# A change to a kernel

A Trainium2 kernel in raw Bass. Each change is traced through the code before it is run; then its result is given, and at the end why.

## The inputs

The reference program's inputs, by name, type and shape:

~~~text
x: float32 [625, 1024]
src: int32 [10625]
dst: int32 [10625]
edge_type_8: int32 [10625]
edge_weight: float32 [10625]
L0_gnn_W: float32 [1024, 1024]
L0_mix_Wq: float32 [1024, 1024]
L0_mix_Wk: float32 [1024, 1024]
L0_mix_Wv: float32 [1024, 1024]
L0_mix_proj: float32 [1024, 256]
L0_ffn_router_w: float32 [1024, 16]
L0_ffn_router_b: float32 [16]
L0_ffn_w_gate: float32 [16, 1024, 1408]
L0_ffn_w_up: float32 [16, 1024, 1408]
L0_ffn_w_down: float32 [16, 1408, 1024]
L0_ffn_sw_gate: float32 [1024, 1408]
L0_ffn_sw_up: float32 [1024, 1408]
L0_ffn_sw_down: float32 [1408, 1024]
L1_gnn_weight: float32 [8, 1024, 1024]
L1_gnn_root: float32 [1024, 1024]
L1_gnn_bias: float32 [1024]
L1_gnn_w_gate: float32 [2048, 1024]
L1_gnn_b_gate: float32 [1024]
L1_mix_Wqkv: float32 [1024, 3072]
L1_mix_bqkv: float32 [3072]
L1_mix_Wout: float32 [1024, 1024]
L1_mix_bout: float32 [1024]
L1_mix_omega: float32 [64, 256]
L1_ffn_w_router: float32 [1024, 8]
L1_ffn_w1: float32 [8, 1024, 64]
L1_ffn_w3: float32 [8, 1024, 64]
L1_ffn_w2: float32 [8, 64, 1024]
L1_ffn_ws1: float32 [1024, 64]
L1_ffn_ws3: float32 [1024, 64]
L1_ffn_ws2: float32 [64, 1024]
~~~

## The kernel

This version passes the check below. Parts that the changes do not touch are left out, as marked.

~~~python
import concourse.bass as bass
from concourse import mybir
ALU = mybir.AluOpType
ACT = mybir.ActivationFunctionType
F32 = mybir.dt.float32
F32R = mybir.dt.float32r
BF16 = mybir.dt.bfloat16
I32 = mybir.dt.int32
U32 = mybir.dt.uint32
U16 = mybir.dt.uint16
I16 = mybir.dt.int16
AX = mybir.AxisListType.X
N, D, T, TP = 625, 1024, 5, 125
# ... lines 14 to 16 left out
NG, GC = 32, 3
NW = NG * GC
NCB = NW // 2
NR, NH, NS = 6, 3, 6
# ... lines 21 to 33 left out
        self.name, self.sem, self.step, self.n, self.at = name, nc.alloc_semaphore(name), step, 0, {}
    def up(self, *keys):
        self.n += self.step
        for k in keys:
            self.at[k] = self.n
        return self.sem, self.step
# ... lines 40 to 50 left out
    def wait_ge(self, sig, *key):
        v = sig.n if not key else sig.at.get(key[0], 0) if self.counting else sig.at[key[0]]
        if v > self.had.get(sig.name, 0):
            self.e.wait_ge(sig.sem, v)
            self.had[sig.name] = v
class Banks:
    def __init__(self, nc):
        self.ps = nc.alloc_psum_tensor("ps", [128, 8, 512], F32)
# ... lines 59 to 61 left out
        self.next, self.held, self.group, self.need, self.outs = 0, set(), {}, {}, {}
# ... lines 63 to 65 left out
        for key, got in self.group.items():
# ... lines 67 to 71 left out
    def take(self, key, n=1, wide=1):
        got, at = [], self.next
# ... lines 74 to 87 left out
        self.group[key] = got
        return got
    def before(self, key, i=None):
        return self.need[key][i] if i is not None else [x for y in self.need[key] for x in y]
    def out(self, key, i=0, tag=None):
        self.outs.setdefault((key, i), []).append(tag)
        return self.emptied[self.group[key][i]].sem, 1
    def done(self, key, i=0, tag=None):
        return self.emptied[self.group[key][i]], (key, i, tag)
    def empty(self, key, i=0):
        return self.emptied[self.group[key][i]], ("all", key, i)
    def one(self, b, rows=128, a=0, n=512):
        return self.ps[0:rows, b, a:a + n]
# ... lines 101 to 106 left out
class Chunk:
    def __init__(self, key, src, n, region, keep=None, pool=False, raw=None, part=0, with_it=()):
        self.key, self.src, self.n, self.region, self.keep, self.pool, self.raw = key, src, n, region, keep, pool, raw
        self.part, self.with_it = part, with_it
class Weights:
# ... lines 112 to 116 left out
    def add_two(self, keys, src, n, region):
        self.add(keys[0], src, n, region, with_it=keys[1:])
        self.add(keys[1], src, n, region, part=1)
    def place_loads(self, raws, highs):
        mine = [c for c in self.all if c.region == 1]
        last_in, held, load = {}, {}, -1
        for i, c in enumerate(mine):
            if not c.part:
# ... lines 125 to 132 left out
            at = slice(c.part * c.n, (c.part + 1) * c.n)
# ... lines 134 to 154 left out
    def due(self, key, done, ahead=None):
# ... lines 156 to 161 left out
class Memory:
# ... lines 163 to 165 left out
    def at(self, name, off, n, dt=F32):
        assert off % 32 == 0 and off + n * (2 if dt in (BF16, U16, I16) else 4) <= self.size, (name, off, n)
        return self.nc.alloc_sbuf_tensor_at(name, [128, n], dt, offset=self.base + off)[:, :]
def mm(e, out, l, r, start, stop):
    return e.matmul(out, l, r, start=start, stop=stop, skip_group_check=True)
def mm3(e, outs, L, Rs, start, stop):
    k = len(outs)
    for part, (l, rp) in enumerate(((L[0], 0), (L[0], 1), (L[1], 0))):
        for i in range(k):
            ins = mm(e, outs[i], l, Rs[i][rp], start and part == 0, stop and part == 2)
    return ins
def mm_high(e, outs, L, highs, start):
    for l, first in ((L[0], start), (L[1], False)):
        for out, r in zip(outs, highs):
            mm(e, out, l, r, first, False)
def mm_low(e, outs, l, lows, stop):
    for out, r in zip(outs, lows):
        ins = mm(e, out, l, r, False, stop)
    return ins
def tt(e, out, x, y, op):
    return e.tensor_tensor(out, x, y, op)
# ... lines 187 to 196 left out
class Program:
    def __init__(self, nc, a, out):
# ... lines 199 to 208 left out
        self.ps = Banks(nc)
# ... lines 210 to 217 left out
        self.ident, self.iota = m["cst"][:, 0:128], m["cst"][:, 128:128 + NT]
# ... lines 219 to 221 left out
    def memory(self, nc):
# ... lines 223 to 232 left out
        def at(name, off, n, dt=F32):
            m[name] = M.at(name, off, n, dt)
        def pair(name, off, n):
            at(name + "_h", off, n, F32R)
            at(name + "_l", off + (n * 4 + 31) // 32 * 32, n, F32R)
        R1, R2, R3, U, W = self.oR1, self.oR2, self.oR3, self.oU, self.oW
# ... lines 239 to 284 left out
            pair(n, R1 + 20480 + i * 8000, 4 * S2)
            at(n, R1 + 20480 + i * 8000 + 4000, 4 * S2)
        pair("s5", R1 + 36480, 4 * TP)
        at("s5", R1 + 38496, 4 * TP)
        for i, n in enumerate(("s3", "s4")):
            pair(n, R3 + 16384 + i * 8000, 4 * S2)
            at(n, R3 + 16384 + i * 8000 + 4000, 4 * S2)
        places = {("B11", 0): W + 16384, ("B11", 1): W + 20480, ("T1", 0): W + 24576, ("T1", 1): W, ("T2", 0): W + 4096, ("T2", 1): W + 8192,
                  ("T4", 0): W + 12288, ("B12", 0): R3, ("B12", 1): R3 + 4096, ("B22", 0): R3 + 8192, ("B22", 1): U, ("B21", 0): U + 4096,
                  ("B21", 1): U + 8192, ("T4", 1): U + 12288}
        for (n, j), o in places.items():
            at(f"{n}_{j}", o, 1024)
            at(f"{n}_{j}_l", o, 1024, F32R)
        for j in range(2):
            at(f"T3_{j}", places["B12", j], 1024)
            at(f"T3_{j}_l", places["B12", j], 1024, F32R)
        at("vrow", U + 4096, 1024)
        at("bh0", R3 + 32384, 1024, F32R)
        at("bh2", U + 16384, 1024, F32R)
        at("csel0", R3, NCB * 128, BF16)
        at("csel1", U, NCB * 128, BF16)
        at("ohr", R3 + 12288, NW * 8, BF16)
        at("seb", R3 + 13824, NW * 4)
        at("gdst", R3 + 15360, NW, I32)
        at("ct", R3 + 36864, NW * 8)
        at("inv", R1 + 40512, T * 8)
        at("wrow", R3 + 36864, NW * 8)
        rows_at = [R3 + 20480, R3 + 24576] + [R3 + 28672, R3 + 32768] + [R1 + i * 4096 for i in range(4)]
        for i in range(2):
# ... lines 314 to 319 stand in the diff
        pair("xe1", R3 + 6272, KD * C0)
        pair("heT", R3 + 12544, FB * C0)
        at("eg", R3 + 21184, F0)
        at("sg", R3 + 32448, NT)
        at("hf", R3 + 34976, NT)
        at("rlt0", R3, NT)
        at("eo", U, 1024)
        pair("hid", U + 4096, 2 * NT)
        at("hid2_h", R1 + 37888, NT, F32R)
        at("hid2_l", R3 + 37504, NT, F32R)
        for i in range(7):
            at(f"yg{i}", R3 + i * 4096 if i < 6 else R1, 1024)
        for i, n in enumerate(("zk", "zq")):
            pair(n, U + i * 10048, 2 * NT)
        pair("kp0", R3, 1280)
        pair("qp0", R3 + 10240, 1256)
        pair("va", R3 + 20320, 1280)
        pair("kw0", R3 + 30560, 256)
        at("et0", R3 + 32608, 1280)
        at("rt", R3 + 37728, 640)
        at("oT", R1, 8 * NT)
        at("vf", R1 + 17600, 640)
        pair("kp1", R1 + 20160, 1280)
        pair("qp1", R1 + 30400, 1256)
        for k in range(KD):
            o = (R1 + 20096 if k < 4 else R3) + (k % 4) * 5056
            at(f"oh{k}", o, NT, F32R)
# ... lines 347 to 353 left out
        pair("cwT", R3 + 25152, NT)
        at("sel", R3 + 30208, NF1 * 128, F32R)
        at("cwa", U, T * 128)
        at("sa", U + 2560, NT)
        for i in range(3):
            at(f"ga{i}", U + (5120, 10240, 12800)[i], NT)
        at("rlt1", U + 15360, NT)
        at("self", U + 7680, NF1 * 128)
        o = [self.oS]
        def small(name, n, dt=F32):
            at(name, o[0], n, dt)
            o[0] += (n * (2 if dt == BF16 else 4) + 31) // 32 * 32
        def spair(name, n):
            small(name + "_h", n, F32R)
            small(name + "_l", n, F32R)
        small("cst", 128 + NT)
        at("tri", R2 + 27232, 128)
        S0 = o[0]
        small("zrow", 128)
        small("ones", 128, F32R)
        small("trib", 128, BF16)
        small("oneb", 128, BF16)
        at("gh2", o[0], D, F32R)
        spair("om", 512)
        for i in range(NR):
            at(f"gr{i}", rows_at[2 + i], D)
            at(f"gl{i}", rows_at[2 + i], D, F32R)
        B = o[0]
# ... lines 382 to 388 stand in the diff
        at("se", B, NW * 4)
        pair("sw", B + 1984, NW)
        at("off", B + 2752, NG, I32)
        at("n32", B + 2880, T, I32)
        at("widx", B + 3040, EC, I32)
        at("idx", B + 3392, EC, I32)
        at("dat2", B + 3744, EC * 4)
        S1 = o[0]
        for n in ("srcf", "dstf", "typf", "w", "bk", "blk"):
            small(n, EC)
        small("dat", EC * 4)
        small("gblk", NG)
        small("goff", NG, I32)
        at("ei", R2 + 27776, 3 * EC, I32)
        for n in ("kvf0", "kvf1"):
            at(n, S1, 256)
            S1 += 1024
        at("cs", S1 - 2048, NW * 8)
        at("kw1_h", S0, 256, F32R)
        at("kw1_l", S1, 256, F32R)
        assert S1 + 1024 <= o[0]
        small("bcol", 7 * 8)
        small("st", T * 12)
        small("mv", T * 2)
        small("r0", T)
        small("r1", T)
        small("r2", T)
        small("nrm", T)
        small("shift", T)
        for i, (n, dt) in enumerate((("gidx", I32), ("gtl", F32), ("gw", F32))):
# ... lines 419 to 426 left out
        for n in ("vs", "sl", "pos", "wi", "sd", "sg_", "sdp"):
# ... lines 428 to 433 left out
    def s(self, name):
        if name not in self.sigs:
            self.sigs[name] = Sig(self.nc, name)
        return self.sigs[name]
# ... lines 438 to 442 left out
    def weights(self):
# ... lines 444 to 506 left out
        for h in range(2):
            for part in (1, 0):
                for i in range(4):
                    if (h, part, i) == (1, 0, 3):
                        W.add(("zgate", h, part, i), a["gate"][part, h, i], 1024, 3, keep=(m["zgp_h"], m["zgp_l"]))
                    else:
                        W.add(("zgate", h, part, i), a["gate"][part, h, i], 1024, 3)
# ... lines 514 to 602 left out
    def sync(self, e):
# ... lines 604 to 611 left out
        for c in self.W.all:
# ... lines 613 to 630 left out
            if c.part:
# ... lines 632 to 663 left out
    def a_high(self, q, key, ahead=None):
# ... lines 665 to 669 left out
    def a_place(self, q, c):
        if c.over:
            q.wait_ge(self.s("product"), c.over.key)
        elif c.key in (("rw1", 0), ("zgate", 1, 0, 3)):
            q.wait_ge(self.s("x_with"), ("bg", T - 1))
        elif c.key == ("w1", 0):
            q.wait_ge(self.s("summed"), (NW - 1, 1))
# ... lines 677 to 685 left out
    def v_low(self, q, key, ahead=None):
# ... lines 687 to 709 left out
    def t_first(self, q, L, keys):
        outs = {key: self.t_pair(q, key) for key in keys}
        for i in range(2):
            q.wait_ge(*self.ps.done(("ln", L, (2, T - 1)[i]), 1, "low"))
            both, _ = self.t_chunk(q, keys[0])
            for k in range(KD):
                for j in range(2):
                    ins = mm(q.e, outs[keys[0]][i], both[:, k * 128:(k + 1) * 128], self.Tk(k)[i][j], k == 0 and j == 0, k == KD - 1 and j == 1)
# ... lines 718 to 728 left out
    def t_trn(self, q, key, name="T"):
# ... lines 730 to 736 left out
        group = (name, *more, h)
# ... lines 738 to 748 left out
        group = (name, *more, h)
# ... lines 750 to 776 left out
        self.ps.held = set()
# ... lines 778 to 782 left out
    def v_add_x(self, q, group, h, stats=None):
# ... lines 784 to 807 left out
        self.ps.held = set(self.ps.take("Wk", 4))
# ... lines 809 to 815 left out
        self.ps.held = set()
    def t_feature(self, q, n, o):
        e, m, ps = q.e, self.m, self.ps
# ... lines 819 to 830 left out
    def t_count(self, q, name, nb, scan):
        e, m, ps = q.e, self.m, self.ps
# ... lines 833 to 838 left out
        mm(e, ps.one(b, TP, 0, nb), m["trib"][0:TP, 0:TP], tot, True, True)
        mm(e, ps.one(b, TP, 64, nb), m["oneb"][0:TP, 0:TP], tot, True, True).then_inc(*self.s("sort_sums").up(name))
# ... lines 841 to 874 left out
    def v_features(self, q):
# ... lines 876 to 894 left out
        stt(e, dat[:, :, 0], blk, -float(TP), srcf, ALU.mult, ALU.add)
# ... lines 896 to 907 left out
        end, base = self.v_ends(q, "weighted", T, 128 * GC, "wssc")
# ... lines 909 to 921 left out
        self.v_groups(q, end, m["o2"][0:1, 0:NG], m["off"][0:1, :], NT, "off")
    def v_buckets(self, q, nb, bucket, soh):
        q.wait_ge(self.s("sorted"))
        tt(q.e, self.m[soh][0:TP, :].rearrange("p (b c) -> p b c", b=nb), self.iota[0:TP, 0:nb].unsqueeze(2).to_broadcast([TP, nb, EC]),
           bucket.unsqueeze(1).to_broadcast([TP, nb, EC]), ALU.is_equal).then_inc(*self.s("sorted").up())
    def v_rank(self, q, name, a, b, soh, ssc):
        c = slice(a * EC, b * EC)
        q.wait_ge(self.s("sorted"))
        q.e.tensor_tensor_scan(self.m[ssc][0:TP, c], self.m["oneb"][0:TP, 0:1].to_broadcast([TP, (b - a) * EC]), self.m[soh][0:TP, c],
                               0.0, ALU.mult, ALU.add).then_inc(*self.s("sorted").up((name, "scan")))
    def v_ends(self, q, name, nb, size, scan):
        e, m, ps, S = q.e, self.m, self.ps, self.s("sorted")
        nch, end, base, n32, one, had = (m[n][0:TP, i:i + nb] for n, i in (("lg", 0), ("lg", nb), ("pr", 0), ("n32", 0), ("o1", 0), ("o2", 0)))
        group = ("counts", name)
        b = ps.group[group][0]
        before, total = ps.one(b, TP, 0, nb), ps.one(b, TP, 64, nb)
# ... lines 938 to 950 left out
        ts(e, nch, nch, 1.0, 1.0 / size, ALU.max, ALU.mult).then_inc(*S.up())
# ... lines 952 to 956 left out
        e.tensor_tensor_scan(end, one, nch, 0.0, ALU.mult, ALU.add).then_inc(*S.up())
# ... lines 958 to 960 left out
        ts(e, nch, nch, float(size), -1.0, ALU.mult, ALU.add).then_inc(*S.up())
# ... lines 962 to 964 left out
    def v_groups(self, q, end, at, off, unit, key):
        e, S = q.e, self.s("sorted")
        iota = self.iota[0:at.shape[0], 0:NG]
        end = end[0:at.shape[0], :]
        q.wait_ge(S)
        ts(e, at, iota, end[:, 0:1], None, ALU.is_ge).then_inc(*S.up())
        for b in range(1, T - 1):
            q.wait_ge(S)
            stt(e, at, iota, end[:, b:b + 1], at, ALU.is_ge, ALU.add).then_inc(*S.up())
        q.wait_ge(S)
        ts(e, off, at[0:1, :], float(unit), None, ALU.mult).then_inc(*S.up(key))
    def v_placed(self, q, name, a, b, base):
# ... lines 977 to 981 left out
        tt(e, st, of(ssc), base[:, a:b].unsqueeze(2).to_broadcast([TP, b - a, EC]), ALU.add).then_inc(*S.up())
        q.wait_ge(S)
        tt(e, st, st, of(soh), ALU.mult).then_inc(*S.up())
# ... lines 985 to 988 left out
    def v_index(self, q, pos, tmp, nch, idx, key):
# ... lines 990 to 992 left out
        ts(e, idx, pos, 1.0 / 128, 1.0 / 256 - 0.5, ALU.mult, ALU.add).then_inc(*S.up())
# ... lines 994 to 996 left out
        stt(e, pos, tmp, -128.0, pos, ALU.mult, ALU.add).then_inc(*S.up())
        q.wait_ge(S)
        stt(e, pos, pos, float(nch), tmp, ALU.mult, ALU.add).then_inc(*S.up())
        q.wait_ge(S)
        e.tensor_copy(idx, pos).then_inc(*S.up(key))
    def v_sort(self, q, step):
# ... lines 1003 to 1015 left out
        if step == 2:
            stt(e, dat[:, :, 0], typf, float(N), srcf, ALU.mult, ALU.add).then_inc(*S.up())
            stt(e, dat[:, :, 1], blk, -float(TP), dstf, ALU.mult, ALU.add).then_inc(*S.up())
            e.tensor_copy(dat[:, :, 2], dstf).then_inc(*S.up())
            e.tensor_copy(dat[:, :, 3], typf).then_inc(*S.up("dat2"))
        if step == 3:
            self.ends = self.v_ends(q, "related", T, 128 * GC, "ssc")
# ... lines 1023 to 1030 left out
    def p_sort(self, q):
# ... lines 1032 to 1040 left out
        for c in range(EC):
            if c == 30:
                e.dma_start(self.d_edges.rearrange("(p c) f -> p (c f)", p=128), m["none"]).then_inc(*self.landed("no_edges").up(1))
            to = bass.IndirectOffsetOnAxis(ap=m["widx"][0:TP, c:c + 1].bitcast(U32), axis=0)
            e.indirect_dma_start(self.d_wedges, to, m["dat"][0:TP, 4 * c:4 * c + 4], None).then_inc(*self.landed("weighted_edges").up(c))
# ... lines 1046 to 1048 left out
    def p_scatter(self, q, part):
        q.wait_ge(self.s("sorted"), "goff")
        for c in range(part * 10, min(part * 10 + 10, EC)):
            to = bass.IndirectOffsetOnAxis(ap=self.m["idx"][0:TP, c:c + 1].bitcast(U32), axis=0)
            q.e.indirect_dma_start(self.d_edges, to, self.m["dat2"][0:TP, 4 * c:4 * c + 4], None).then_inc(*self.landed("edges").up(c))
# ... lines 1054 to 1067 left out
        e, ps = q.e, self.ps
        buf, _ = self.layernorm_of(L)
        key = ("ln", L, t)
# ... lines 1071 to 1085 left out
    def a_normalize(self, q, L, t):
        m = self.m
        q.wait_ge(self.s("deviation"), (L, "shift", 3 if L and t > 2 else 0))
        q.e.activation(self.layernorm_of(L)[0][t], rows(self.x, T)[:, t, :], ACT.Identity, bias=m["shift"][0:TP, t:t + 1],
                       scale=m["nrm"][0:TP, t:t + 1]).then_inc(*self.s("normalized").up((L, t)))
# ... lines 1091 to 1116 left out
        ps = self.ps
# ... lines 1118 to 1127 left out
    def v_deviation(self, q, L, a, b):
# ... lines 1129 to 1134 left out
        tt(e, r1, r2, r2, ALU.mult).then_inc(*S.up())
        q.wait_ge(S)
        tt(e, r1, r1, r0, ALU.mult).then_inc(*S.up())
        q.wait_ge(S)
        ts(e, r1, r1, -0.5, 1.5, ALU.mult, ALU.add).then_inc(*S.up())
        q.wait_ge(S)
        tt(e, rs, r2, r1, ALU.mult).then_inc(*S.up())
        q.wait_ge(S)
        stt(e, shift, m["mv"][0:TP, 2 * a:2 * b:2], -1.0, rs, ALU.mult, ALU.mult).then_inc(*S.up((L, "shift", a)))
# ... lines 1144 to 1148 left out
        key = ("ln", L, t)
# ... lines 1150 to 1171 left out
    def v_layernorm(self, q, L):
# ... lines 1173 to 1178 left out
        ts(q.e, self.layernorm_of(L)[0][3], rows(self.x, T)[:, 3, :], self.m["mv"][0:TP, 6:7], self.m["nrm"][0:TP, 3:4],
           ALU.subtract, ALU.mult).then_inc(*self.s("normalized_by_vector").up((L, 3)))
# ... lines 1181 to 1190 left out
        m, ps = self.m, self.ps
# ... lines 1192 to 1202 left out
    def t_mix0(self, q):
        e, m, ps = q.e, self.m, self.ps
# ... lines 1205 to 1255 left out
        for t in range(T):
            for c in range(2):
                L = self.Tt(c, t, "qf")
                for j in range(2):
                    ins = mm(e, ps.one(b, TP, t * 100, 100), L[j], m["ones"][:, 0:100], c == 0 and j == 0, c == 1 and j == 1)
        ins.then_inc(*S.up("zs"))
    def t_num(self, q, h, t):
        m, ps = self.m, self.ps
        key = ("num", h, t)
# ... lines 1265 to 1276 left out
        group, h, _, x0, x1, hi, _ = piece
# ... lines 1278 to 1283 left out
        group, h, _, x0, x1, hi, _ = piece
        q.wait_ge(*self.ps.done(group, 0, h))
        q.e.activation(hi, x1, ACT.Copy).then_inc(*self.s("elu_high").up((*group, h)))
    def a_mix0(self, q):
        e, m, ps = q.e, self.m, self.ps
# ... lines 1289 to 1313 left out
        e.dma_start(self.ei[0:E0 * C0, :].rearrange("(p r) (c d) -> p (r c) d", p=112, d=128),
                    m["zrow"][0:112, :].unsqueeze(1).to_broadcast([112, 112, 128])).then_inc(*self.landed("no_tokens").up(0))
# ... lines 1316 to 1326 left out
        group, h, src, x0, x1, hi, lo = piece
        key = (*group, h)
# ... lines 1329 to 1337 left out
        e, ps = q.e, self.ps
        group, h, src, x0, x1, hi, lo = piece
        key = (*group, h)
# ... lines 1341 to 1346 left out
        e, m, ps = q.e, self.m, self.ps
# ... lines 1348 to 1394 left out
    def v_num(self, q, h, t):
        c = slice(t * D + h * 512, t * D + (h + 1) * 512)
        key = ("num", h, t)
        q.wait_ge(self.s("mix0_sums"), key)
        q.wait_ge(self.s("over_sum"), 0)
        stt(q.e, self.x[:, c], self.ps.one(self.ps.group[key][0], TP), self.m["nrm"][0:TP, t:t + 1], self.x[:, c], ALU.mult, ALU.add).then_inc(*self.ps.out(key))
        self.xd = self.ps.done(key)
    def t_adjacency(self, q):
        e, m, ps = q.e, self.m, self.ps
        for g in range(NG):
            outs = self.t_pair(q, ("weight", g))
            for c in range(g * GC, (g + 1) * GC):
                od = m[f"od{c % 14}"]
                q.wait_ge(self.s("targets"), c)
                for j, n in enumerate(("lh", "ll")):
                    q.wait_ge(self.s("sources_weighted"), (("high", "low")[j], c))
                    for h in range(2):
                        ins = mm(e, outs[h][0:TP], m[f"{n}{c % 4}"][:, 0:TP], od[:, h * H:(h + 1) * H], c == g * GC and j == 0, c == g * GC + GC - 1 and j == 1)
# ... lines 1413 to 1417 left out
    def a_adjacency(self, q):
        e, m, ps = q.e, self.m, self.ps
        for c in range(NW):
# ... lines 1421 to 1427 left out
            e.activation(lh, lc, ACT.Copy, scale=m["sw_h"][:, c:c + 1].bitcast(F32)).then_inc(*self.s("sources_weighted").up(("high", c)))
            e.activation(ll, lc, ACT.Copy, scale=m["sw_l"][:, c:c + 1].bitcast(F32)).then_inc(*self.s("sources_weighted").up(("low", c)))
    def v_targets(self, q, c):
# ... lines 1431 to 1435 left out
        ts(q.e, self.m[f"od{c % 14}"], self.iota, self.m["se"][:, 4 * c + 1:4 * c + 2], None, ALU.is_equal).then_inc(*self.s("targets").up(c))
    def v_adjacency(self, q):
        e, m, ps, regs = q.e, self.m, self.ps, self.regs
        for g in range(NG):
            if g % 2 and g < 4 * T - 4:
                self.v_num(q, g // 2 // T, g // 2 % T)
            for c in range(g * GC + 14, min(g * GC + 17, NW)):
                self.v_targets(q, c)
            if g % 8 == 0:
                q.wait_ge(self.s("sorted"), "off")
                e.reg_load(regs, m["off"][0:1, g:g + 8])
            q.wait_ge(self.s("chunk"), g * GC + GC - 1)
# ... lines 1448 to 1454 left out
    def p_adjacency(self, q):
# ... lines 1456 to 1459 left out
        for c in range(NW):
# ... lines 1461 to 1464 left out
            e.tensor_scalar(m[f"lc{c % 12}"], self.iota[:, 0:128], se[:, c, 0:1], None, ALU.is_equal).then_inc(*self.s("sources").up(c))
# ... lines 1466 to 1468 left out
        e, m, ps = q.e, self.m, self.ps
# ... lines 1470 to 1490 left out
        e, m, ps = q.e, self.m, self.ps
# ... lines 1492 to 1516 left out
    def t_route(self, q, R, step):
        e, m, ps = q.e, self.m, self.ps
        if step == 0:
# ... lines 1520 to 1522 left out
            for i, t in ((0, 2), (1, T - 1)):
                q.wait_ge(*ps.done(("ln", (1, 3)[R], t), 1, "low"))
                for k in range(KD):
                    for j in range(2):
                        ins = mm(e, outs[i], both[:, k * 128:(k + 1) * 128], self.Tk(k)[i][j], k == 0 and j == 0, k == KD - 1 and j == 1)
# ... lines 1528 to 1536 left out
        if step == 5 and R == 0:
# ... lines 1538 to 1541 left out
            for t in range(T):
                for u in range(t + 1):
                    l = m["trib"][0:TP, 0:TP] if u == t else m["oneb"][0:TP, 0:TP]
                    ins = mm(e, ps.one(b, TP, t * 16, 16), l, m["cb"][0:TP, u * 16:(u + 1) * 16], u == 0, u == t)
# ... lines 1546 to 1569 left out
    def v_route(self, q, R, step):
        e, m, ps, S = q.e, self.m, self.ps, self.s("routed")
# ... lines 1572 to 1574 left out
        wide = lambda z: z.unsqueeze(2).to_broadcast([TP, T, ne])
# ... lines 1576 to 1597 left out
        if step == 3:
# ... lines 1599 to 1603 left out
            tt(e, pr, pr, wide(m5), ALU.mult).then_inc(*S.up())
# ... lines 1605 to 1610 left out
        if step == 4:
# ... lines 1612 to 1614 left out
            iot = self.iota[0:TP, 0:ne].unsqueeze(1).to_broadcast([TP, T, ne])
            for k, n in enumerate(("o1", "o2")):
                o = m[n][0:TP, 0:T * ne].rearrange("p (t e) -> p t e", t=T)
                tt(e, o, iot, i8f[:, :, k:k + 1].to_broadcast([TP, T, ne]), ALU.is_equal).then_inc(*S.up((R, "best")))
# ... lines 1619 to 1626 left out
    def v_chosen(self, q):
# ... lines 1628 to 1637 left out
        tt(e, v2, v8[:, :, 0:2], m5.unsqueeze(2).to_broadcast([TP, T, 2]), ALU.mult).then_inc(*S.up())
        tt(e, m["cb"][0:TP, :], m["o1"][0:TP, :], m["o2"][0:TP, :], ALU.add).then_inc(*S.up((0, "chosen")))
    def v_places(self, q, step):
        e, m, ps, S = q.e, self.m, self.ps, self.s("routed")
        pf, wi, sd, sg, sdp = (m[n][0:TP, :] for n in ("pos", "wi", "sd", "sg_", "sdp"))
        r3 = lambda z: z.rearrange("p (t k) -> p t k", t=T)
        if step == 6:
            q1, pos = m["q1"][0:TP, :], r3(pf)
            q.wait_ge(self.s("place_sums"), 0)
            for k, n in enumerate(("o1", "o2")):
                q.wait_ge(S)
                tt(e, q1, ps.one(ps.group["places"][0], TP, 0, 80), m[n][0:TP, :], ALU.mult).then_inc(*ps.out("places", 0, k))
                q.wait_ge(*ps.done("places", 0, k))
                e.tensor_reduce(pos[:, :, k], q1.rearrange("p (t e) -> p t e", t=T), AX, ALU.add).then_inc(*S.up())
        if step == 7:
# ... lines 1653 to 1655 left out
            stt(e, r3(sg), i8k, float(C0), r3(pf), ALU.mult, ALU.add)
            ts(e, sdp, self.iota[0:TP, 0:2 * T], float(TP), m["bcol"][0:TP, 33:34], ALU.mult, ALU.add).then_inc(*S.up())
# ... lines 1658 to 1660 left out
            tt(e, sd, sg, sdp, ALU.subtract).then_inc(*S.up())
            q.wait_ge(S)
            tt(e, sd, sd, wi, ALU.mult).then_inc(*S.up())
            q.wait_ge(S)
            tt(e, sd, sd, sdp, ALU.add).then_inc(*S.up())
            q.wait_ge(S)
            e.tensor_copy(m["sdi"][0:TP, :], sd).then_inc(*S.up("to"))
            ts(e, pf, pf, float(C0 - 1), None, ALU.min).then_inc(*S.up())
            q.wait_ge(S)
            stt(e, r3(sg), i8k, float(C0), r3(pf), ALU.mult, ALU.add).then_inc(*S.up())
            q.wait_ge(S)
            e.tensor_copy(m["sgi"][0:TP, :], sg).then_inc(*S.up("from"))
            tt(e, m["vs"][0:TP, :], m["vs"][0:TP, :], wi, ALU.mult).then_inc(*S.up("share"))
# ... lines 1674 to 1695 left out
        e, m, ps = q.e, self.m, self.ps
# ... lines 1697 to 1712 left out
    def v_unit(self, q, i):
        e, m, ps = q.e, self.m, self.ps
# ... lines 1715 to 1717 left out
        elif kind == "up":
# ... lines 1719 to 1724 left out
            tt(e, two(m["hf"]), ps.two(ps.group["swu", z][0]), two(m["sg"]), ALU.mult).then_inc(*ps.out(("swu", z)))
# ... lines 1726 to 1768 left out
        ps, xin = self.ps, self.m["xin"]
# ... lines 1770 to 1777 left out
        ps = self.ps
        ps.held = set(ps.group["wg", x]) if n == "wu" else set()
        bs = ps.take((n, x), 3)
        ps.held = set()
# ... lines 1782 to 1797 left out
        ps = self.ps
# ... lines 1799 to 1807 left out
        ps = self.ps
        ps.held = set(ps.group["wu", x + 1]) if x < E0 - 1 else set()
        bs = ps.take(("down", x), 2)
        ps.held = set()
# ... lines 1812 to 1826 left out
    def a_experts(self, q):
        e, m, ps = q.e, self.m, self.ps
# ... lines 1829 to 1875 left out
        for i in range(6, 2 * T):
            y = m[f"yg{i % 7}"][0:TP, :]
            q.wait_ge(self.landed(f"gathered{i % 7}"), i)
            e.activation(y, y, ACT.Copy, scale=m["vs"][0:TP, i:i + 1]).then_inc(*self.s("gathered_weighted").up(i))
# ... lines 1880 to 1919 left out
        e, m, ps = q.e, self.m, self.ps
# ... lines 1921 to 1974 left out
    def v_product(self, q, x, i):
        m, ps = self.m, self.ps
# ... lines 1977 to 1979 left out
        tt(q.e, m["eg"][0:C0, a:b], ps.one(ps.group["wu", x][i], C0, 0, b - a), m["eg"][0:C0, a:b], ALU.mult).then_inc(*ps.out(("wu", x), i))
    def v_combine(self, q, t):
        m = self.m
        c = slice(t * D, (t + 1) * D)
        for k in range(2):
# ... lines 1985 to 1988 left out
            stt(q.e, self.x[:, c], m[f"yg{i % 7}"][0:TP, :], m["vs"][0:TP, i:i + 1], self.x[:, c], ALU.mult, ALU.add).then_inc(*self.s("combined").up(i))
            self.xd = self.s("combined"), i
    def p_experts(self, q):
        e, m = q.e, self.m
        q.wait_ge(self.s("routed"), "to")
        q.wait_ge(self.landed("no_tokens"), 0)
        for i in range(2 * T):
            q.wait_ge(*self.normalized(1, i // 2))
            to = bass.IndirectOffsetOnAxis(ap=m["sdi"][0:TP, i:i + 1].bitcast(U32), axis=0)
            e.indirect_dma_start(self.ei[:, :], to, m["xn"][0:TP, (i // 2) * D:(i // 2 + 1) * D], None).then_inc(*self.landed("placed").up(i))
# ... lines 1999 to 2013 left out
            of = bass.IndirectOffsetOnAxis(ap=m["sgi"][0:TP, i:i + 1].bitcast(U32), axis=0)
            e.indirect_dma_start(m[f"yg{i % 7}"][0:TP, :], None, self.eo[:, :], of).then_inc(*self.landed(f"gathered{i % 7}").up(i))
        q.wait_ge(*self.ps.done(("swd", FB - 5, 1), T - 1))
        for i in range(6, 2 * T):
            x = self.x[:, i // 2 * D:(i // 2 + 1) * D]
            q.wait_ge(self.s("gathered_weighted"), i)
            if i % 2:
                q.wait_ge(self.s("combined_by_gpsimd"), i - 1)
            tt(e, x, x, m[f"yg{i % 7}"][0:TP, :], ALU.add).then_inc(*self.s("combined_by_gpsimd").up(i))
    def p_keep(self, q):
        for t in range(T):
            q.wait_ge(*self.normalized(2, t))
            for f, g in shares(TP):
                q.e.dma_start(self.d_xn[f:g, t * D:(t + 1) * D], self.m[f"lnx{t}"][f:g, :]).then_inc(*self.landed("kept_rows").up(t))
    def om(self, s, a, b):
        return tuple(self.m["om_" + j][:, s * 256 + a:s * 256 + b] for j in "hl")
    def blocks(self):
        keys = [(n, h, i) for n in ("root", "Wout") for h in range(2) for i in range(4)] + [("zgate", 0, 1, i) for i in range(4)]
        return [(b, key, 10 * b) for b, key in enumerate(keys)]
    def t_sum(self, q, slot):
        m, ps = self.m, self.ps
        if slot not in self.summed_at:
            return
        c = self.summed_at[slot]
        g, j = c // GC, c % GC
        key = ("sum", g)
        if j == 0:
# ... lines 2041 to 2047 stand in the diff
                for emptied in ps.before(key, h):
                    q.wait_ge(*emptied)
            for i, part in enumerate((m[f"gh{c % NH}"], m[f"gl{c % NR}"])):
                ins = mm(q.e, ps.one(ps.group[key][h], TP), m[f"gs{c % NS}"][:, 0:TP], part[:, h * 512:(h + 1) * 512],
                         j == 0 and i == 0, j == GC - 1 and i == 1)
# ... lines 2053 to 2069 stand in the diff
        else:
            q.wait_ge(self.s("summed"), (c - NH, 1))
# ... lines 2072 to 2077 stand in the diff
        m, ps = self.m, self.ps
        if g % 8 == 0:
            q.wait_ge(self.s("sorted"), "goff")
            q.e.reg_load(self.regs, m["goff"][0:1, g:g + 8])
        v = q.e.snap(self.regs[g % 8], min_val=0, max_val=(T - 1) * D)
        for h in range(2):
            u = m["ua"][0:TP, h * 512:(T - 1) * D + h * 512 + 512][:, bass.ds(v, 512)]
            q.wait_ge(self.s("summed"), (g * GC + GC - 1, h))
            q.wait_ge(*self.ud)
            tt(q.e, u, ps.one(ps.group["sum", g][h], TP), u, ALU.add).then_inc(*ps.out(("sum", g), h))
            self.ud = ps.done(("sum", g), h)
    def p_rows(self, q):
        e, m = q.e, self.m
        for t in range(T):
            q.wait_ge(self.landed(f"y_{t}"), 7)
        q.wait_ge(self.s("feature_low"), ("q", 7, 1))
        for f, g in shares(TP):
            e.dma_start(m["row"][f:g, :], self.a["brow"][2, f:g, :]).then_inc(*self.landed("row").up("gate"))
        q.wait_ge(self.s("attention_sums"), ("out", 7, 0))
        for c in range(NW):
            if c >= NR:
                q.wait_ge(self.s("summed"), (c - NR, 1))
            elif c > 1:
                q.wait_ge(self.s("out_low"), 7)
            of = bass.IndirectOffsetOnAxis(ap=m["gidx"][:, c:c + 1].bitcast(U32), axis=0)
            e.indirect_dma_start(m[f"gr{c % NR}"], None, self.d_y[:, :], of).then_inc(*self.landed(f"rows{c % NR}").up(c))
        q.wait_ge(self.s("product"), ("Wout", 1, 3))
        for t in range(T):
# ... lines 2106 to 2120 left out
        ps = self.ps
# ... lines 2122 to 2134 left out
        for j, key in ((0, ("rel", 0, 1, 2)), (1, ("rel", 0, 1, 3))):
# ... lines 2136 to 2169 left out
        e, m, ps = q.e, self.m, self.ps
# ... lines 2171 to 2193 left out
        ps = self.ps
        self.slot_banks = [1, 2, 3, 4, 5]
        ps.held, ps.next = {0, 6, 7}, 1
        ps.take(("root", 0), T)
        ps.held, ps.next = set(self.slot_banks), 6
# ... lines 2199 to 2201 left out
        ps.next = 0
        self.t_turn_values(q, 7, 0)
        self.t_root(q, 0, (1,))
        ps.next = 0
        self.t_turn_values(q, 7, 1)
        ps.next = 6
        self.t_attend(q, 7, 0)
        self.t_root(q, 1, (0,))
        ps.next = 6
# ... lines 2211 to 2213 left out
        ps = self.ps
# ... lines 2215 to 2228 left out
        m, ps = self.m, self.ps
# ... lines 2230 to 2237 left out
        m, ps = self.m, self.ps
        key = ("k", p, s)
# ... lines 2240 to 2248 left out
        m, ps = self.m, self.ps
        key = ("q", p, s)
# ... lines 2251 to 2258 left out
    def t_values(self, q, p, s):
        m, ps = self.m, self.ps
        key = ("kv", p, s)
# ... lines 2262 to 2264 left out
        q.wait_ge(self.s("feature_low"), ("k", p, s))
# ... lines 2266 to 2273 left out
        ps = self.ps
        key = ("kw", p, s)
# ... lines 2276 to 2282 left out
    def t_attend(self, q, p, s):
        m, ps = self.m, self.ps
        key = ("out", p, s)
        outs = self.t_pair(q, key)
        q.wait_ge(*ps.done(("kw", p, s), 0, "low"))
        q.wait_ge(self.s("feature_low"), ("q", p, s))
# ... lines 2289 to 2294 left out
        ps = self.ps
# ... lines 2296 to 2303 left out
    def a_feature(self, q, kind, p, s):
        e, m, ps = q.e, self.m, self.ps
        dst, cut, et = self.feature_of(kind, p, s)
        q.wait_ge(self.s("attention_sums"), (kind, p, s))
        q.wait_ge(self.s("z_low") if s == 0 else self.s("feature_low"), ("z" + kind, p, 1) if s == 0 else (kind, p, 0))
# ... lines 2309 to 2314 left out
    def v_feature(self, q, kind, p, s):
        m, ps = self.m, self.ps
# ... lines 2317 to 2321 left out
        lo_of(q.e, cut(m[dst + "_l"], c), cut(et, c), cut(m[dst + "_h"], c)).then_inc(*self.s("feature_low").up((kind, p, s)))
    def a_z(self, q, nm, p):
        e, m, ps = q.e, self.m, self.ps
        col = (8 if nm == "zk" else 0) + p
        bias = m["bcol"][:, col:col + 1]
        zf = m["et0" if nm == "zk" else "et1"][:, 0:2 * NT].rearrange("p (s i n) -> p s i n", s=2, i=2)
        A, B = slice(0, 64), slice(64, 128)
# ... lines 2329 to 2331 left out
        if p:
            q.wait_ge(self.s("feature_low"), (nm[1], p - 1, 1))
        else:
            q.wait_ge(self.landed("kept_rows"), T - 1)
            q.wait_ge(self.s("x_with"), "bout")
            q.wait_ge(self.s("row_weights"), 0)
        e.activation(zf[A, 0], ps.two(b, A), ACT.Identity, bias=bias[A]).then_inc(*ps.out(("qkv", col), 0, 0))
        e.activation(zf[B, 0], ps.two(b, A), ACT.Square, bias=bias[A]).then_inc(*ps.out(("qkv", col), 0, 1))
        e.activation(zf[B, 1], ps.two(b, B), ACT.Identity, bias=bias[B]).then_inc(*ps.out(("qkv", col), 0, 2))
        e.activation(zf[A, 1], ps.two(b, B), ACT.Square, bias=bias[B]).then_inc(*ps.out(("qkv", col), 0, 3))
    def v_z(self, q, nm, p):
        e, m, ps = q.e, self.m, self.ps
# ... lines 2344 to 2355 left out
        e, m, ps = q.e, self.m, self.ps
# ... lines 2357 to 2415 left out
    def a_part(self, q, k):
        q.wait_ge(self.s("attended"), k)
# ... lines 2418 to 2439 left out
    def v_out(self, q, p, s):
# ... lines 2441 to 2443 left out
        if p:
            q.wait_ge(self.s("attended"), p - 1)
        ts(q.e, rt[num], self.ps.two(self.ps.group["out", p, s][0], den), 1e-6, None, ALU.add).then_inc(*self.ps.out(("out", p, s), 0, "den"))
    def v_over(self, q, p):
        m, ps = self.m, self.ps
# ... lines 2449 to 2454 left out
        tt(q.e, o, o, rt, ALU.mult).then_inc(*self.s("attended").up(p))
    def v_attention(self, q):
        e, m, ps = q.e, self.m, self.ps
# ... lines 2458 to 2512 left out
        self.ps.next = 6
    def part(self, kh, t):
# ... lines 2515 to 2518 left out
    def jobs(self, n):
        two_of = lambda g, lhs, start, tag=None: [(g, i, lhs(i), start, tag) for i in range(2)]
        return {"B11": two_of("Y", lambda i: self.part(0, i), True) + [("V", 0, self.part(0, 4), True, None)],
                "T1": two_of("Z", lambda i: self.mixed("s1", i), True),
                "T2": two_of("Y", lambda i: self.mixed("s2", i), False, "p1"),
                "B21": two_of("X", lambda i: self.part(1, i), True) + [("V", 0, self.part(1, 4), False, None)],
                "T3": two_of("Y", lambda i: self.mixed("s3", i), False, "u2") + [("V", 1, self.part(0, 4), True, None)],
                "B22": two_of("Z", lambda i: self.mixed("s4", i), False, "c22") + [("V", 1, self.mixed("s5", 0, TP), False, None)],
                "T4": two_of("Y", lambda i: self.part(1, i + 2), False, "u3")}[n]
# ... lines 2528 to 2534 left out
        ps = self.ps
# ... lines 2536 to 2566 left out
    def t_counts(self, q):
        m, ps = self.m, self.ps
# ... lines 2569 to 2571 left out
        for c in range(NW):
            q.wait_ge(self.s("count_targets"), c // (NCB // 2))
            i, j = c // NCB, c % NCB
            ins = mm(q.e, ps.one(bs[i], 128, j * 8, 8), m[f"csel{i}"][:, j * 128:(j + 1) * 128], m["ohr"][:, c * 8:(c + 1) * 8], True, True)
# ... lines 2576 to 2606 left out
    def a_block_high(self, q, r, s):
        n, j = STEPS[s]
        hi, src, _ = self.block(r, s)
        if n[0] == "B":
# ... lines 2611 to 2623 left out
    def v_block_mixed(self, q, r, n, j):
# ... lines 2625 to 2633 left out
        for z in (x, y):
            if z[0] == "B":
# ... lines 2636 to 2647 left out
        ps = self.ps
# ... lines 2649 to 2659 left out
        ps = self.ps
        for g, n, tag, step, at, (h, t) in ((("V", 0, None, 9, 2, (0, 4)), ("V", 1, None, 11, 2, (1, 4)), ("Y", 0, "c21", 13, 0, (0, 2)), ("Y", 1, "c21", 13, 1, (0, 3))) if r == 8 else ()):
# ... lines 2662 to 2680 left out
    def v_relations(self, q):
# ... lines 2682 to 2708 left out
                        self.v_add(q, 2 * t + 1)
        for j in range(2):
            self.v_block_mixed(q, 1, "T1", j)
            self.v_block_low(q, 1, j)
        self.v_mixed(q, 1)
        self.v_last(q)
        self.v_mixed(q, 2)
        for j in range(2):
            self.v_block_mixed(q, 1, "T2", j)
        for r in range(1, 9):
            for s in range(NSTEP):
                if s + 2 < NSTEP:
                    self.v_block_low(q, r, s + 2)
                elif r < 8:
                    self.v_block_low(q, r + 1, s + 2 - NSTEP)
                elif s == NSTEP - 2:
                    self.v_low(q, ("qkv", 8), 1)
                self.v_block_leaves(q, r, s)
                if s < 2:
                    self.v_block_mixed(q, r, "T4", s)
                if s == 0:
                    for j in range(2):
                        self.v_block_mixed(q, r, "T3", j)
                if r == 1 and s in (1, 3, 4):
                    self.v_mixed(q, {1: 3, 3: 4, 4: 5}[s])
                if r == 1 and s > 4 and s % 2:
                    self.v_counts(q, (s - 5) // 2)
# ... lines 2736 to 2743 stand in the diff
        S = self.s("edge_columns")
        if step == 0:
            q.wait_ge(self.landed("edges_again"), 0)
            ts(e, m["gidx"], seb[:, :, 0], 0.0, None, ALU.max).then_inc(*S.up())
            ts(e, m["gdst"], seb[:, :, 2], 0.0, None, ALU.max).then_inc(*S.up("indices"))
            e.tensor_copy(m["gtl"], seb[:, :, 1]).then_inc(*S.up("targets"))
            tt(e, m["ohr"].rearrange("p (c r) -> p c r", r=8), self.iota[:, 0:8].unsqueeze(1).to_broadcast([128, NW, 8]),
               seb[:, :, 3].unsqueeze(2).to_broadcast([128, NW, 8]), ALU.is_equal).then_inc(*S.up("relations"))
            q.wait_ge(S, "targets")
        n = NCB // 2
        a = step % 2 * n
        tt(e, m[f"csel{step // 2}"].rearrange("p (c n) -> p c n", c=NCB)[:, a:a + n, :], self.iota[:, 0:128].unsqueeze(1).to_broadcast([128, n, 128]),
           m["gtl"][:, step * n:(step + 1) * n].unsqueeze(2).to_broadcast([128, n, 128]), ALU.is_equal).then_inc(*self.s("count_targets").up(step))
    def v_counted(self, q):
        ps = self.ps
        q.wait_ge(self.s("counted"), 0)
        for i in range(2):
            q.e.tensor_copy(self.m["cs"][0:TP, i * NCB * 8:(i + 1) * NCB * 8], ps.one(ps.group["cnt"][i], TP, 0, NCB * 8)).then_inc(*ps.out("cnt", i))
    def v_counts(self, q, t):
        e, m, ps = q.e, self.m, self.ps
        S = self.s("counts")
        cs, ct, inv = m["cs"][0:TP, :], m["ct"][0:TP, :], m["inv"][0:TP, :]
        for i in range(2):
            q.wait_ge(*ps.done("cnt", i))
        by = lambda z: z.rearrange("p (g k) -> p g k", g=NG)
        q.wait_ge(S)
        stt(e, by(ct), m["gblk"][0:TP, :].unsqueeze(2).to_broadcast([TP, NG, GC * 8]), float(t), by(cs), ALU.is_equal, ALU.mult).then_inc(*S.up())
# ... lines 2771 to 2777 left out
    def v_weights(self, q):
        e, m = q.e, self.m
        by = lambda n: m[n].rearrange("p (c r) -> p c r", r=8)
        q.wait_ge(self.landed("row_weights"), NW - 1)
        tt(e, by("wrow"), by("wrow"), by("ohr"), ALU.mult).then_inc(*self.s("row_weights").up())
        q.wait_ge(self.s("row_weights"))
        e.tensor_reduce(m["gw"], by("wrow"), AX, ALU.add).then_inc(*self.s("row_weights").up(0))
    def p_relations(self, q):
# ... lines 2786 to 2793 left out
        for c in range(NW):
# ... lines 2795 to 2797 left out
            e.indirect_dma_start(m["wrow"][:, c * 8:(c + 1) * 8], None, self.d_inv[:, :], of).then_inc(*self.landed("row_weights").up(c))
# ... lines 2799 to 2829 left out
        for b, key, slot in self.blocks():
# ... lines 2831 to 2842 left out
    def v_window(self, q):
        ps = self.ps
        ahead = 2
        self.ud = self.landed("bias_of_u"), 0
        for b, key, slot in self.blocks():
            for i in range(10):
# ... lines 2849 to 2854 left out
                if c is not None and c % GC == GC - 1:
                    self.v_sum(q, c // GC)
# ... lines 2857 to 2874 left out
    def t_gate(self, q):
        ps = self.ps
        for h in range(2):
# ... lines 2878 to 2882 left out
            for part in (1, 0):
                for i in range(4):
                    if h and not part and i > 1:
# ... lines 2886 to 2888 left out
                    key = ("zgate", h, part, i)
                    hi, lo = self.t_chunk(q, key)
                    first, last = part == 1 and i == 0, part == 0 and i == 3
                    for at, (j, t) in enumerate([(j, t) for j in range(2) for t in range(T)] if not last else [(j, t) for t in range(T) for j in range(2)]):
# ... lines 2893 to 2896 left out
                        if not part and not h:
# ... lines 2898 to 2900 left out
                        ins = mm3(q.e, [ps.one(bs[t], TP)], self.Tt(k, t, "T" if part else "uT"), [(hi[:, c], lo[:, c])], first and j == 0, last and j == 1)
# ... lines 2902 to 2905 left out
                        if not h and part:
# ... lines 2907 to 2920 left out
        ps = self.ps
        key = ("turned_u", t)
# ... lines 2923 to 2936 left out
    def a_turned_u(self, q, t):
        u = self.m["ua"][0:TP, t * D:(t + 1) * D]
        q.wait_ge(self.s("turned_u"), t)
        q.wait_ge(self.s("summed"), (NW - 1, 1))
# ... lines 2941 to 2945 left out
        e, m, ps = q.e, self.m, self.ps
# ... lines 2947 to 2958 left out
    def a_gate(self, q):
        for h in range(2):
            for part in (1, 0):
                for i in range(4):
                    self.a_high(q, ("zgate", h, part, i))
                    if (h, part, i) == (0, 0, 0):
                        self.a_turned_u(q, 4)
        self.a_high(q, ("rw1", 0))
    def v_gate(self, q):
        e, m, ps = q.e, self.m, self.ps
        for h in range(2):
            for part in (1, 0):
                for i in range(4):
                    self.v_low(q, ("zgate", h, part, i))
                    if (h, part, i) == (0, 0, 0):
                        self.v_turned_u(q, 4)
            for t in range(T):
# ... lines 2976 to 2982 left out
                tt(e, z, ps.one(ps.group["z", h][t], TP), z, ALU.mult).then_inc(*ps.out(("z", h), t))
# ... lines 2984 to 2994 left out
    def p_gate(self, q):
# ... lines 2996 to 2998 left out
        for t in range(T):
# ... lines 3000 to 3002 left out
            tt(e, tb, m["ua"][0:TP, t * D:(t + 1) * D], m["row"][0:TP, :], ALU.mult).then_inc(*self.s("bias_times").up(t))
# ... lines 3004 to 3028 left out
    def t_weigh(self, q, j):
# ... lines 3030 to 3034 left out
        for i in range(2):
            for jj, n in enumerate(("cwT_h", "cwT_l")):
                ins = mm(q.e, outs[i], m["sel"][:, j * 128:(j + 1) * 128], m[n][:, i * H:(i + 1) * H], jj == 0, jj == 1)
        ins.then_inc(*self.s("cwj").up(j))
    def a_ffn(self, q):
        e, m, ps = q.e, self.m, self.ps
        self.a_route(q, 1, 0)
        for j in range(NF1):
# ... lines 3043 to 3056 left out
            to, of = (slice(0, 128),) * 2 if j < NF1 - 1 else (slice(64, 128), slice(0, 64))
            e.activation(two(m["sa"][to]), ps.two(ps.group[self.first(j)][0], of), ACT.Silu).then_inc(*ps.out(self.first(j), 0, "gate"))
# ... lines 3059 to 3067 left out
    def v_ffn(self, q):
        e, m, ps = q.e, self.m, self.ps
        self.v_route(q, 1, 0)
        for j in range(NF1):
# ... lines 3072 to 3091 left out
            tt(e, g, ps.two(ps.group[self.second(j)][0], p), two(m["sa"][p]), ALU.mult).then_inc(*ps.out(self.second(j), 0, "times"))
            if j == NF1 - 1:
                self.v_low(q, ("w2", 0, 0))
            for i in self.weighed(j):
# ... lines 3096 to 3100 left out
                tt(e, two(g), ps.two(ps.group["cwj", i][0], p), two(g), ALU.mult).then_inc(*ps.out(("cwj", i)))
# ... lines 3102 to 3107 left out
    def v_weighted(self, q):
# ... lines 3109 to 3118 left out
        stt(e, cwa[:, :, 0:8], pr, 2.0 / 3.0, o1, ALU.mult, ALU.mult).then_inc(*S.up((1, "cwa")))
# ... lines 3120 to 3189 left out
~~~

## The check

Each version is built for the chip and then run in the instruction-level simulator with its race detector on. The run must end, and the outputs must be finite and agree with the reference within bounds. A version can fail by a data race, a semaphore race, a deadlock, NaN or inf, wrong values, a read of memory that it has not written, or a refusal by the build. The simulator fills memory that was never written with NaN and refuses most reads of bytes that still belong to an earlier tile. The race detector takes semaphore waits and drains, with what follows from them, as order. Queue order serves between TensorE's matmuls and transposes, except in the row-tile case below; on another engine it does not order a compute instruction's write after an earlier compute instruction's read, whatever the distance. It also counts as data races, when nothing orders them, two engines on one PSUM bank and 32-partition quadrant, reads included; two matmuls from different row tiles of one tiling mode into one bank and quadrant; and two Pool instructions in which different Q7 cores both read or both write the same 16 partitions, the cores being counted from each operand's start partition. A wait on an engine's compute instruction covers its earlier compute instructions. Most reads of SBUF or PSUM bytes last written under another tensor's name are refused, padding included.

## Change 1, to the kernel above

~~~diff
--- before.py
+++ after.py
@@ -314,6 +314,8 @@
             at(f"gh{i}", rows_at[i], D, F32R)
         for i in range(NS):
             at(f"gs{i}", R3 + 36864 + i * 512, 128, F32R)
+        for i in range(2):
+            at(f"gs_of{i}", R3 + 36864 + i * GC * 512, GC * 128, F32R)
         at("xn", R3 + 2560, 5120)
         at("xin", R1, 1024)
         pair("xe0", R3, KD * C0)
@@ -382,7 +384,7 @@
         small("et1", 1280)
         at("row", B, 1024)
         for i in range(2):
-            at(f"go{i}", B + 4096 + i * 512, 128)
+            pass
         at("bh1", B, 1024, F32R)
         at("rwp", B, 1024, F32R)
         at("none", B, NW * 4)
@@ -2041,7 +2043,7 @@
             ps.next = self.sum_next
             ps.take(key, 2)
             self.sum_next = ps.next
-        q.wait_ge(self.s("row_targets"), c)
+        q.wait_ge(self.s("row_targets"), c // GC)
         q.wait_ge(self.s("rows_low"), c)
         for h in range(2):
             if j == 0:
@@ -2053,17 +2055,6 @@
             ins.then_inc(*self.s("summed").up((c, h)))
     def a_rows(self, q, c):
         m = self.m
-        off, to = m[f"go{c % 2}"], m[f"gs{c % NS}"]
-        if c >= NS:
-            q.wait_ge(self.s("summed"), (c - NS, 1))
-        else:
-            q.wait_ge(self.s("feature_low"), ("q", 7, 1))
-            if c:
-                q.wait_ge(self.s("attended"), 7)
-        q.e.activation(off, self.iota[:, 0:128], ACT.Abs, bias=m["gtl"][:, c:c + 1]).then_inc(*self.s("row_offsets").up(c))
-        q.wait_ge(self.s("row_offsets"), c)
-        q.wait_ge(self.s("row_weights"), 1)
-        q.e.activation(to, off, ACT.Relu, bias=m["sd"][:, 0:1], scale=-1.0).then_inc(*self.s("row_targets").up(c))
         q.wait_ge(self.landed(f"rows{c % NR}"), c)
         if c < NH:
             q.wait_ge(self.s("attention_sums"), ("out", 7, 1))
@@ -2072,6 +2063,16 @@
         q.e.activation(m[f"gh{c % NH}"], m[f"gr{c % NR}"], ACT.Copy, scale=m["gw"][:, c:c + 1]).then_inc(*self.s("rows_high").up(c))
     def v_rows(self, q, c):
         m = self.m
+        if c % GC == 0:
+            g = c // GC
+            if g > 1:
+                q.wait_ge(self.s("summed"), (c - GC - 1, 1))
+            else:
+                q.wait_ge(self.s("attended"), 7)
+                q.wait_ge(self.s("feature_low"), ("q", 7, 1))
+                q.wait_ge(self.s("edge_columns"), "targets")
+            tt(q.e, m[f"gs_of{g % 2}"].rearrange("p (c n) -> p c n", c=GC), self.iota[:, 0:128].unsqueeze(1).to_broadcast([128, GC, 128]),
+               m["gtl"][:, c:c + GC].unsqueeze(2).to_broadcast([128, GC, 128]), ALU.is_equal).then_inc(*self.s("row_targets").up(g))
         q.wait_ge(self.s("rows_high"), c)
         stt(q.e, m[f"gl{c % NR}"], m[f"gr{c % NR}"], m["gw"][:, c:c + 1], m[f"gh{c % NH}"].bitcast(F32), ALU.mult, ALU.subtract).then_inc(*self.s("rows_low").up(c))
     def v_sum(self, q, g):
@@ -2736,8 +2737,6 @@
                 if s > 9 and r < 8:
                     self.v_block_mixed(q, r + 1, *(("T1", 0), ("T1", 1), ("T2", 0), ("T2", 1))[s - 10])
         self.v_weights(q)
-        q.e.memset(self.m["sd"][:, 0:1], 1.0).then_inc(*self.s("row_weights").up())
-        q.e.tensor_scalar(self.m["gtl"], self.m["gtl"], -1.0, None, ALU.mult).then_inc(*self.s("row_weights").up(1))
     def v_edges(self, q, step):
         e, m = q.e, self.m
         seb = m["seb"].rearrange("p (c f) -> p c f", f=4)
~~~

### Trace

1. The hunks, in order.
- Hunk 1 adds `gs_of0` and `gs_of1`, F32R, 384 columns each, at `R3 + 36864 + i * 1536`. `gs0` to `gs5` stay allocated.
- Hunk 2 drops `go0` and `go1`.
- Hunk 3 makes `t_sum` wait on `row_targets` key `c // GC` in place of `c`.
- Hunk 4 removes from `a_rows` the Abs and Relu activations that wrote `go` and `gs{c % NS}`, with their waits.
- Hunk 5 adds to `v_rows` one `is_equal` per group into `gs_of{g % 2}`, incrementing `row_targets` key `g`.
- Hunk 6 removes the memset of `sd[:, 0:1]`, the negation of `gtl`, and two `row_weights` increments.

2. Bytes. `gs{i}` covers `R3 + 36864 + 512 i` for 512 bytes, so the six tensors cover 36864 to 39936. `gs_of0` covers 36864 to 38400 (384 × 4 = 1536 bytes) and `gs_of1` covers 38400 to 39936. The range is the same, so there is no growth, and both offsets are multiples of 32 as `Memory.at` asserts. For g = 0, chunks 0 to 2 fall on `gs0` to `gs2`, inside `gs_of0`. For g = 1, chunks 3 to 5 fall on `gs3` to `gs5`, inside `gs_of1`. For g = 31, chunks 93 to 95 give 93 % 6 = 3, 4, 5, and `g % 2` = 1. The byte layout matches the reader on every trip.

3. Values. The old pair computed relu(1 − |iota − target|) with `gtl` negated, which for whole numbers is 1 at the target and 0 elsewhere. The new line compares `iota[:, 0:128]` with `gtl[:, c:c + GC]`, and hunk 6 leaves `gtl` un-negated. The result is the same one-hot selector. The shapes are [128, 3, 128] on all three operands; the last slice is `gtl[:, 93:96]`, within NW = 96. Other readers of the negated `gtl` or of `sd[:, 0:1]`, if any, lie in lines left out.

4. Operand legality. All three operands are in SBUF and start at partition 0, so the two inputs share a quadrant and the hang condition of the Trainium skill, "VectorE: DVE Perf Modes", does not arise. The output is F32R, which is the dtype that the matmul operand `gs` has; `v_rows` writes `gl`, also F32R, from the same engine. The broadcasts have zero steps on sources only. Nothing in the printed lines points to a refusal.

5. Semaphore keys. `row_targets` now has keys 0 to 31, counts 1 to 32, all incremented by VectorE. `t_sum` for c = 0, 1, 2 waits for count 1, for c = 3 for count 2, for c = 95 for count 32. Each key is produced at `c % GC == 0`. `row_weights` loses key 1. Its printed waiter was in the removed block; `a_z` waits on key 0, still raised by `tensor_reduce(m["gw"], ...)`. `row_offsets` disappears with both its producer and its waiter.

6. Does the new write overtake an earlier matmul read? For g = 2, c = 6, the wait is `summed` key `(c - GC - 1, 1)` = (2, 1), the last chunk of group 0, the previous user of `gs_of0`. For g = 17, c = 51, it is (47, 1), the last chunk of group 15. For g = 31, c = 93, it is (89, 1), group 29. A wait on a TensorE instruction covers its earlier ones, so all reads of the slot are done. Closed by that wait.

7. Can that wait deadlock? `summed (2, 1)` needs `row_targets` 0 and `rows_low` 2, both raised by VectorE in `v_rows(0)` to `v_rows(2)`. The `stt` of `v_rows(6)` already depended on `rows{0}` chunk 6 behind `summed (0, 1)` and on `rows_high` 6 behind `summed (3, 1)`, by `c - NH` = 3. So VectorE stood behind `summed (3, 1)` at this point before, and (2, 1) is earlier. For g ≤ 1 the waits `attended` 7, `feature_low ("q", 7, 1)` and `edge_columns "targets"` are raised by VectorE itself in `v_over`, `v_feature` and `v_edges`. The old ScalarE code waited on `attended` only `if c`, so chunk 0 was allowed before `attended` 7. The position of `v_rows(0)` against `v_over(7)` is in lines left out. `rows_high` 0 needs `attention_sums ("out", 7, 1)`, the last attention sums.

8. First writes against earlier tenants. `et0` covers 32608 to 37728 and `rt` covers 37728 to 40288, both overlapping `gs_of0`. `feature_low ("q", 7, 1)` and `attended` 7 are the waits that guarded them, and both now precede the first write. `ct` and `wrow` at 36864 to 39936 were last read by VectorE in `v_weights`, and later overwritten by `et0` behind `a_z`'s wait on `row_weights` 0. `gtl` is written by `tensor_copy(m["gtl"], ...)` and the wait on "targets" covers the new read.

9. Waits lost by `a_rows`. The remaining activation reads `gw`, which was covered by `row_weights` 1. ScalarE waits on `row_weights` 0 in `a_z` for p = 0, in the attention phase that precedes the rows, and key 0 is the write of `gw`. The write of `gh{c % NH}` keeps its own waits on `attention_sums` and `summed (c - NH, 1)`, and the read of `gr` keeps `rows{c % NR}`. No access of `a_rows` is left bare.

10. Who writes the bytes under the name that is read? `t_sum` is unchanged at the matmul: `mm(..., m[f"gs{c % NS}"][:, 0:TP], part[...], ...)`. The only writer of `gs{c % NS}` was `q.e.activation(to, off, ACT.Relu, ...)`, with `to = m[f"gs{c % NS}"]`, and hunk 4 removes it. The new writer is `m[f"gs_of{g % 2}"]`. `Memory.at` calls `alloc_sbuf_tensor_at(name, ...)` for each name, so `gs0` and `gs_of0` are two tensors over the same bytes. No hunk rebinds `m["gs0"]` to a view of `gs_of0`.

11. Following it through. At c = 0, TensorE passes `row_targets` count 1 and `rows_low` 0, then reads `gs0[:, 0:125]`, bytes 36864 to 37364 of each partition. The wait guarantees that the last write to those bytes was the `is_equal` under the name `gs_of0`. The check refuses most reads of bytes last written under another tensor's name. The kernel does alias names elsewhere, and `gr`/`gl` shows the accepted form: `gl` is written under its own name by the `stt` before `t_sum` reads it as `gl`. Here `gs0` is never written at all, so the first summing matmul is refused.

12. Weighing. The waits of steps 6, 8 and 9 close the races, the values agree, and no build refusal shows. A deadlock or missing key over `attended` 7 rests on unseen ordering and is only possible. The name mismatch of steps 10 and 11 is certain on every schedule and is met at chunk 0 of `t_sum`. The forecast is a refused read of `gs0`, whose bytes belong to `gs_of0`.

Verdict before the run: it reads memory that it has not written, or goes out of bounds (chance of passing: 7 in 100).

### Result

The version read memory that it had not written, or went out of bounds.

~~~text
RuntimeError: Attempt to read data for sbuf tensor gs0_214 (id: 172) accessed memory that's potentially conflicting with
  - gs_of0_220 (line 168, 
~~~

## Trying a fix

Steps 10 and 11 found this: `gs0_214` is the operand of `t_sum`, `gs_of0_220` the name that `v_rows` wrote. Line 168, where the message is cut, matches the return of `Memory.at`. The read needs the writer's name, at column `j * 128` of `gs_of{g % 2}`.

~~~diff
--- before.py
+++ after.py
@@ -2051,5 +2051,5 @@
                     q.wait_ge(*emptied)
             for i, part in enumerate((m[f"gh{c % NH}"], m[f"gl{c % NR}"])):
-                ins = mm(q.e, ps.one(ps.group[key][h], TP), m[f"gs{c % NS}"][:, 0:TP], part[:, h * 512:(h + 1) * 512],
+                ins = mm(q.e, ps.one(ps.group[key][h], TP), m[f"gs_of{g % 2}"][:, j * 128:j * 128 + TP], part[:, h * 512:(h + 1) * 512],
                          j == 0 and i == 0, j == GC - 1 and i == 1)
             ins.then_inc(*self.s("summed").up((c, h)))
~~~

Writer and reader now share one name. The slices start at columns 0, 128 and 256; the last ends at 381 of 384, on the same bytes as before. No wait or allocation changes. The run got as far as the read of `gs0`, so the `attended` 7 wait did not block. A race with a left-out tenant, or a left-out reader of the negated `gtl`, could still show, but is less likely than a pass. Chance of passing: 87 in 100.

The patched version passed the check.

The pass confirms that the shared name was all the check wanted; no hunk was tested alone, nor was the patched version run on a chip. Bytes, waits and order stay as they were, so the patch quiets the check and the program does the same. It gives up nothing of the change. No printed line now uses `gs0` to `gs5`; if no left-out line does, their allocations could go.

## Why change 1 failed

The rule comes from the check's description: most reads of SBUF or PSUM bytes last written under another tensor's name are refused. In the passing kernel the Relu activation into ``to = m[f"gs{c % NS}"]`` wrote each selector under the name that `t_sum` read, and `row_targets` ordered the two.

By the code only the checker objects: a chip would read the same bytes behind the same `row_targets` wait (not run).

The trace in hindsight. Step 10 decided it, and step 11 named the pair that the message reports.

Step 8 has two false statements. "`ct` and `wrow` ... last read by VectorE in `v_weights`": `v_weights` reads `wrow` and `ohr`; `ct` appears in `v_counts`. "later overwritten by `et0`": `et0` ends at 37728, so it covers 864 of the 3072 bytes; 37728 to 39936 lie under `rt`.

Steps 3 and 7 rested on left-out lines, step 9 on an unprinted call order. The patched version keeps hunks 1 to 6 and passed in the simulator, which settles there the doubts over `attended` 7, the un-negated `gtl`, `sd[:, 0:1]` and the lost `row_weights` wait.

To carry over. When a change moves a buffer's writer to a new allocation over the same bytes, check the name under which each remaining reader reads them. Matching offsets and waits do not satisfy this check, which refuses most reads of SBUF or PSUM bytes last written under another tensor's name.
